# A change to a kernel

A Trainium2 kernel in Tile. Each change is traced through the code before it is run; then its result is given, and at the end why.

## The inputs

From the reference program:

~~~python
kernel_name = 'mk_xattn_seq_d2_seqx_r2_eb1a96'
~~~

The reference program's inputs, by name, type and shape:

~~~text
x: float32 [4, 1024, 1024]
ctx_2048: float32 [4, 64, 1024]
mask_Bx1xSxS2_ff0: float32 [4, 1, 1024, 64]
mask_BxS2_bf1: bool [4, 64]
L0_xattn_Wq: float32 [1024, 1024]
L0_xattn_bq: float32 [1024]
L0_xattn_Wk: float32 [1024, 256]
L0_xattn_bk: float32 [256]
L0_xattn_Wv: float32 [1024, 256]
L0_xattn_bv: float32 [256]
L0_xattn_Wo: float32 [1024, 1024]
L0_xattn_bo: float32 [1024]
L0_xattn_gamma: float32 [1024]
L0_xattn_beta: float32 [1024]
L1_xattn_Wq: float32 [1024, 1024]
L1_xattn_Wk: float32 [1024, 1024]
L1_xattn_Wv: float32 [1024, 1024]
L1_xattn_Wo: float32 [1024, 1024]
L1_xattn_ln_gamma: float32 [1024]
L1_xattn_ln_beta: float32 [1024]
L1_xattn_gate: float32 [1]
~~~

## The kernel

This version passes the check below.

~~~python
from contextlib import ExitStack
import concourse.bass as bass
import concourse.tile as tile
from concourse import mybir
from concourse.masks import make_identity
from concourse._compat import with_exitstack
F32 = mybir.dt.float32
U8 = mybir.dt.uint8
AF = mybir.ActivationFunctionType
ALU = mybir.AluOpType
AX = mybir.AxisListType
P = 128
H = 1024
KC = H // P
HK = KC // 2
HW = H // 2
B = 4
L = 1024
S = 64
NTOK = B * L
SUB = 8
TB = SUB * P
HT = TB // 2
NSUB = NTOK // P
NBLK = NTOK // TB
NPAIR = NSUB // 2
Q = 32
NQ = P // Q
QW = H // NQ
PPB = NPAIR // B
HEADS0 = 32
BY_HEAD = 16, 8
SCALE0 = 1.0 / 32.0**0.5
SCALE1 = 64.0**-0.5
EPS0 = 1e-6
EPS1 = 1e-5
MASKED = -3.0e38
LEAST_MAX = -1.0e38
@with_exitstack
def tile_two_cross_attentions(
    ctx: ExitStack,
    tc: tile.TileContext,
    x: bass.AP,
    cx: bass.AP,
    mask0: bass.AP,
    mask1: bass.AP,
    wq0: bass.AP,
    bq0: bass.AP,
    wk0: bass.AP,
    bk0: bass.AP,
    wv0: bass.AP,
    bv0: bass.AP,
    wo0: bass.AP,
    bo0: bass.AP,
    gamma0: bass.AP,
    beta0: bass.AP,
    wq1: bass.AP,
    wk1: bass.AP,
    wv1: bass.AP,
    wo1: bass.AP,
    gamma1: bass.AP,
    beta1: bass.AP,
    gate: bass.AP,
    y: bass.AP,
):
    nc = tc.nc
    def sub_ap(t):
        return slice(t * P, (t + 1) * P)
    const = ctx.enter_context(tc.tile_pool(name="const", bufs=1))
    dram = ctx.enter_context(tc.tile_pool(name="dram", bufs=1, space=bass.MemoryType.DRAM))
    wpool = ctx.enter_context(tc.tile_pool(name="weights", bufs=7))
    small = ctx.enter_context(tc.tile_pool(name="small", bufs=4))
    ps_wx = ctx.enter_context(tc.tile_pool(name="ps_wx", bufs=4, space=bass.MemoryType.PSUM))
    ps_big = ctx.enter_context(tc.tile_pool(name="ps_big", bufs=2, space=bass.MemoryType.PSUM))
    def big():
        return ps_big.tile([P, 1024], F32, tag="big", name="big")
    def one():
        return big()[:, 0:512]
    def wx():
        return ps_wx.tile([P, 512], F32, tag="wx", name="wx")
    x1 = [dram.tile([2 * P, H], F32, tag=f"x1_{t}", name=f"x1_{t}") for t in range(NPAIR)]
    p0 = [dram.tile([P, 2048], F32, tag=f"p0_{t}", name=f"p0_{t}") for t in range(NSUB)]
    p1 = [dram.tile([2 * P, H], F32, tag=f"p1_{t}", name=f"p1_{t}") for t in range(NPAIR)]
    oTd = [dram.tile([P, KC, 2 * P], F32, tag=f"oT_{t}", name=f"oTd_{t}") for t in range(NPAIR)]
    qTd = [dram.tile([P, KC, TB], F32, tag=f"qT_{t}", name=f"qTd_{t}") for t in range(NBLK)]
    v0d = dram.tile([B * S, 256], F32, tag="v0d", name="v0d")
    kTd = dram.tile([P, KC, B * S], F32, tag="kTd", name="kTd")
    vTd = dram.tile([P, KC, B * S], F32, tag="vTd", name="vTd")
    ad = dram.tile([B, H, H], F32, tag="ad", name="ad")
    bd = dram.tile([B, H, H], F32, tag="bd", name="bd")
    wq1T = dram.tile([KC, P, KC, P], F32, tag="wq1T", name="wq1T")
    def open_pool(stack, name, bufs, side="left"):
        return stack.enter_context(tc.tile_pool(name=name, bufs=bufs, side=side, reuse_waits="tile"))
    def new_block(tag, name):
        return wpool.tile([P, HK, HW], F32, tag=tag, name=name)
    def block_of(w, i, j, tag, name, turned=False):
        t = new_block(tag, name)
        cols = slice(j * HW, (j + 1) * HW)
        if turned == "heads":
            rows = w.rearrange("(c g i e d) o -> c i e d g o", c=2, g=4, i=2, e=2)
            for a in range(NQ):
                nc.sync.dma_start(
                    out=t[a * Q : (a + 1) * Q], in_=rows[a // 2, a % 2, i][:, :, cols]
                )
        elif turned:
            rows = w.rearrange("(a k j) o -> a j k o", a=NQ, j=Q)
            for a in range(NQ):
                nc.sync.dma_start(
                    out=t[a * Q : (a + 1) * Q], in_=rows[a, :, i * HK : (i + 1) * HK, cols]
                )
        else:
            nc.sync.dma_start(
                out=t, in_=w[i * HW : (i + 1) * HW, cols].rearrange("(k p) o -> p k o", p=P)
            )
        return t
    def left_weight(w, tag, name):
        r = {"A11": block_of(w, 0, 0, tag, f"{name}_A11", True)}
        r["A12"] = block_of(w, 1, 0, tag, f"{name}_A12", True)
        r["S2"] = new_block(tag, f"{name}_S2")
        r["S3"] = block_of(w, 0, 1, tag, f"{name}_A21", True)
        r["S1"] = new_block(tag, f"{name}_S1")
        r["S4"] = new_block(tag, f"{name}_S4")
        r["A22"] = block_of(w, 1, 1, tag, f"{name}_A22", True)
        tt = nc.vector.tensor_tensor
        return r, [
            lambda: tt(r["S1"], r["S3"], r["A22"], ALU.add),
            lambda: tt(r["S3"], r["A11"], r["S3"], ALU.subtract),
            lambda: tt(r["S2"], r["S1"], r["A11"], ALU.subtract),
            lambda: tt(r["S4"], r["A12"], r["S2"], ALU.subtract),
        ]
    def right_sums(r):
        tt = nc.vector.tensor_tensor
        return [
            lambda: tt(r["T1"], r["T1"], r["B11"], ALU.subtract),
            lambda: tt(r["T2"], r["B22"], r["T1"], ALU.subtract),
            lambda: tt(r["T3"], r["T2"], r["B11"], ALU.subtract),
            lambda: tt(r["N4"], r["B21"], r["T2"], ALU.subtract),
        ]
    def right_loads(w, tag, name, turned=False):
        r = {}
        def load(n, i, j):
            r[n] = block_of(w, i, j, tag, f"{name}_B{i + 1}{j + 1}", turned)
        def last():
            load("B21", 1, 0)
            for n in ("T3", "T2", "N4"):
                r[n] = new_block(tag, f"{name}_{n}")
        return r, [lambda: load("B11", 0, 0), lambda: load("T1", 0, 1), lambda: load("B22", 1, 1), last]
    def right_weight(w, tag, name, turned=False):
        r, loads = right_loads(w, tag, name, turned)
        run(loads)
        return r, right_sums(r)
    def run(steps):
        for s in steps:
            s()
    attention = ExitStack()
    kv0pool = open_pool(attention, "kv0", 1, "right")
    early_cm = ExitStack()
    xpools = [open_pool(early_cm, "xrows_0", 4, "right")]
    kv1_cm = ExitStack()
    kv1pool = open_pool(kv1_cm, "kv1", 2, "right")
    scratch_cm = ExitStack()
    scratch = open_pool(scratch_cm, "scratch", 1)
    cnat = []
    for i in range(2):
        t = scratch.tile([P, H], F32, tag="cnat", name=f"ctx_{i}", bufs=2)
        nc.sync.dma_start(out=t, in_=cx[i * P : (i + 1) * P, :])
        cnat.append(t)
    wkv0 = []
    for w, n in ((wk0, "wk0"), (wv0, "wv0")):
        t = wpool.tile([P, KC, 256], F32, tag="wb", name=n)
        nc.sync.dma_start(out=t, in_=w.rearrange("(k p) o -> p k o", p=P))
        wkv0.append(t)
    def constant(ap, shape, name, dt=F32, pool=const):
        t = pool.tile(shape, dt, tag=name, name=name)
        nc.sync.dma_start(out=t, in_=ap)
        return t
    bk_sb = constant(bk0, [P, 2], "bk")
    bv_sb = constant(bv0.partition_broadcast(P), [P, 256], "bv", F32, scratch)
    bq_sb = constant(bq0, [P, KC], "bq")
    gamma1_sb = constant(gamma1, [P, KC], "gamma1")
    beta1_sb = constant(beta1, [P, KC], "beta1")
    mask1_sb = constant(mask1.partition_broadcast(P), [P, B, S], "mask1", U8)
    gate_sb = constant(gate.partition_broadcast(P), [P, 1], "gate")
    w1k = {(i, j): block_of(wk1, i, j, "wb", f"wk1_{i}{j}") for j in range(2) for i in range(2)}
    w1v = {(i, j): block_of(wv1, i, j, "wb", f"wv1_{i}{j}") for j in range(2) for i in range(2)}
    w_q, w_q_sums = left_weight(wq0, "wa", "wq0")
    def load_quarters(t, rows, queue=nc.sync):
        v = rows.rearrange("(u i) (a w) -> a i u w", i=Q, a=NQ)
        for a in range(NQ):
            queue.dma_start(out=t[a * Q : (a + 1) * Q], in_=v[a])
    order = [(blk, i) for blk in range(NBLK) for i in range(4)]
    ahead = []
    free = [4, 2]
    def more_rows():
        while order and free[order[0][0] > 1]:
            blk, i = order.pop(0)
            free[blk > 1] -= 1
            xq = xpools[blk > 1].tile([P, 2 * NQ, QW], F32, tag="x", name=f"xq{blk}_{i}")
            at = blk * TB + i * 2 * P
            load_quarters(xq, x[at : at + 2 * P, :])
            ahead.append(xq)
    def done_with_rows(blk):
        free[blk > 1] += 1
        if len(xpools) > 1 or order[0][0] < 2:
            more_rows()
    more_rows()
    ident = const.tile([P, P], F32, tag="ident", name="ident")
    make_identity(nc, ident)
    key_bias = const.tile([P, B, S], F32, tag="kbias", name="key_bias")
    nc.vector.tensor_copy(key_bias, mask1_sb)
    nc.vector.tensor_scalar(key_bias, key_bias, 1.0, -MASKED, ALU.subtract, ALU.mult)
    def normalize_steps(t, eps, name, late=False, scaled=None):
        st = small.tile([P, 2, 6], F32, tag="st", name=f"st_{name}")
        mv = small.tile([P, 2], F32, tag="mv", name=f"mv_{name}")
        rstd = small.tile([P, 1], F32, tag="rstd", name=f"rstd_{name}")
        def stats(i):
            r = nc.vector.bn_stats(st[:, i, :], t[:, i * 512 : (i + 1) * 512])
            if late:
                tc.keep_in_program_order(r)
        def deviation():
            nc.vector.bn_aggr(mv, st.rearrange("p a b -> p (a b)"))
            nc.vector.tensor_scalar(rstd, mv[:, 1:2], eps, None, ALU.add)
            nc.scalar.activation(rstd, rstd, AF.Sqrt)
        def scale():
            nc.vector.reciprocal(rstd, rstd)
            if not scaled:
                nc.vector.tensor_scalar(t, t, mv[:, 0:1], rstd, ALU.subtract, ALU.mult)
                return
            nc.vector.scalar_tensor_tensor(t, t, mv[:, 0:1], scaled[0], ALU.subtract, ALU.mult)
        def shift():
            nc.vector.scalar_tensor_tensor(t, t, rstd, scaled[1], ALU.mult, ALU.add)
        return [lambda: stats(0), lambda: stats(1), deviation, scale] + ([shift] if scaled else [])
    def transpose_ctx(layer):
        ct = scratch.tile([P, KC, B * S], F32, tag="ct", name=f"ctxT{layer}", bufs=2)
        for k in range(KC):
            ps = one() if k % 2 else wx()
            for i in range(2):
                nc.tensor.transpose(ps[:, i * P : (i + 1) * P], cnat[i][:, sub_ap(k)], ident)
            if layer == 0 and k % 2:
                nc.scalar.copy(ct[:, k, :], ps[:, 0:256])
            elif layer == 0:
                nc.vector.tensor_copy(ct[:, k, :], ps[:, 0:256])
            else:
                nc.vector.tensor_scalar(
                    ct[:, k, :], ps[:, 0:256], gamma1_sb[:, k : k + 1], beta1_sb[:, k : k + 1],
                    ALU.mult, ALU.add,
                )
        return ct
    kv0 = kv0pool.tile([P, 1536], F32, tag="kv0", name="kv0")
    nc.gpsimd.memset(kv0[:, 0:1024], 0.0)
    k0bd = kv0[:, 0:1024].rearrange("p (b c n) -> p b c n", b=B, c=2)
    v0 = kv0[:, 1024:1536].rearrange("p (b c i d) -> p b c i d", b=B, c=2, i=2)
    ct = transpose_ctx(0)
    for c in range(2):
        ps = one()
        for k in range(KC):
            nc.tensor.matmul(
                ps[:, 0:256], wkv0[0][:, k, sub_ap(c)], ct[:, k, :], start=(k == 0), stop=(k == KC - 1)
            )
        for j in range(4):
            q = slice(j * 32, (j + 1) * 32)
            nc.vector.tensor_scalar(
                k0bd[q, :, c, (j % 2) * S : (j % 2 + 1) * S], ps[q, 0:256].rearrange("p (b s) -> p b s", b=B),
                bk_sb[q, c : c + 1], SCALE0, ALU.add, ALU.mult,
            )
    for i in range(2):
        run(normalize_steps(cnat[i], EPS1, f"ctx{i}", True))
    for bb in range(2):
        ps = one()
        for k in range(KC):
            nc.tensor.matmul(
                ps[:, 0:256], ct[:, k, sub_ap(bb)], wkv0[1][:, k, :],
                start=(k == 0), stop=(k == KC - 1),
            )
        v = scratch.tile([P, 256], F32, tag="v0", name=f"v0_{bb}", bufs=2)
        nc.vector.tensor_tensor(v, ps[:, 0:256], bv_sb, ALU.add)
        nc.sync.dma_start(out=v0d[sub_ap(bb), :], in_=v)
    for e in range(2):
        for i in range(2):
            j = 2 * i + e
            for c in range(2):
                at = c * P + j * 32
                nc.sync.dma_start(
                    out=v0[e * S : (e + 1) * S, :, c, i, :],
                    in_=v0d[:, at : at + 32].rearrange("(b s) d -> s b d", b=B),
                )
    ct = transpose_ctx(1)
    kv1 = []
    for w, dst, n in ((w1k, kTd, "k1"), (w1v, vTd, "v1")):
        kvT = kv1pool.tile([P, KC, B * S], F32, tag="k1", name=n)
        for c in range(KC):
            ps = one() if c % 2 else wx()
            for k in range(KC):
                nc.tensor.matmul(
                    ps[:, 0:256], w[k // HK, c // HK][:, k % HK, sub_ap(c % HK)], ct[:, k, :],
                    start=(k == 0), stop=(k == KC - 1),
                )
            nc.scalar.copy(kvT[:, c, :], ps[:, 0:256])
        kv1.append((dst, kvT))
    tanh_gate = const.tile([P, 1], F32, tag="tanh", name="tanh_gate")
    nc.scalar.activation(tanh_gate, gate_sb, AF.Tanh)
    run(w_q_sums)
    def two():
        b = big()
        return [b[:, 0:512], b[:, 512:1024]]
    def copy_out(dst, ps):
        if isinstance(ps, list):
            for h, bank in enumerate(ps):
                nc.scalar.copy(dst[:, h * 512 : (h + 1) * 512], bank)
        else:
            nc.scalar.copy(dst, ps)
    def turn(nat, dst, singles=False):
        ps = [wx(), wx()] if singles else big()
        for k in range(KC):
            at = ps[k // HK][:, sub_ap(k % HK)] if singles else ps[:, sub_ap(k)]
            nc.tensor.transpose(at, nat[:, sub_ap(k)], ident)
        if singles:
            for h, bank in enumerate(ps):
                nc.scalar.copy(
                    dst[:, h * HK : (h + 1) * HK], bank.rearrange("p (k l) -> p k l", k=HK)
                )
        else:
            nc.scalar.copy(dst, ps.rearrange("p (k l) -> p k l", k=KC))
    def turn_quarters(t, dst, ks):
        k0, k1 = ks
        return nc.vector.transpose(
            dst.rearrange("p k (u i) -> p k u i", i=Q),
            t[:, :, k0 * Q : k1 * Q].rearrange("p u (k j) -> p k u j", j=Q),
        )
    def left_out(o, pool, name):
        a11, a21 = o[:, 0:HK, 0:P], o[:, 0:HK, P : 2 * P]
        a12, a22 = o[:, HK:KC, 0:P], o[:, HK:KC, P : 2 * P]
        s = {n: pool.tile([P, HK, P], F32, tag=n, name=f"{n}_{name}") for n in ("S1", "S2", "S4")}
        nc.vector.tensor_tensor(s["S1"], a21, a22, ALU.add)
        nc.vector.tensor_tensor(s["S2"], s["S1"], a11, ALU.subtract)
        nc.vector.tensor_tensor(a21, a11, a21, ALU.subtract)
        nc.vector.tensor_tensor(s["S4"], a12, s["S2"], ALU.subtract)
        return {"A11": a11, "A12": a12, "A22": a22, "S3": a21, **s}
    def products(a, w, r, bias=None, tail=None):
        fresh = set()
        banks = {}
        def product(name, s, m, first, last):
            if first:
                banks[name] = wx()
            for k in range(HK):
                nc.tensor.matmul(
                    banks[name], a[s][:, k, :], w[m][:, k, :],
                    start=first and k == 0, stop=last and k == HK - 1, skip_group_check=True,
                )
        def add(u, n, name):
            bank = banks[name]
            at = r[u][:, n * 512 : (n + 1) * 512]
            if bias is None or (u, n) in fresh:
                nc.vector.tensor_tensor(at, bank, at, ALU.add)
            else:
                fresh.add((u, n))
                at = at.rearrange("p (h s) -> p h s", s=S)
                nc.vector.tensor_tensor(
                    at, bank.rearrange("p (h s) -> p h s", s=S),
                    bias.unsqueeze(1).to_broadcast([P, 512 // S, S]), ALU.add,
                )
        def step(name, s, m, first, last, u, n):
            if s == "A22" and tail:
                tail()
            product(name, s, m, first, last)
            add(u, n, name)
        order = [
            ("X", "A11", "B11", True, False, 0, 0),
            ("X", "S2", "T2", False, False, 1, 0),
            ("V", "S3", "T3", True, False, 1, 1),
            ("X", "S1", "T1", False, False, 1, 1),
            ("X", "S4", "B22", False, True, 0, 1),
            ("V", "A22", "N4", False, True, 1, 0),
            ("W", "A12", "B21", True, True, 0, 0),
        ]
        return [lambda o=o: step(*o) for o in order]
    def project(a, w, r, fill, bias=None, tail=None):
        share = -(-len(fill) // 7)
        for step in products(a, w, r, bias, tail):
            step()
            for _ in range(min(share, len(fill))):
                fill.pop(0)()
    def softmax_front(s, floor, name, late=False):
        mx = small.tile([P, 16], F32, tag="mx", name=f"mx_{name}")
        def largest():
            r = nc.vector.tensor_reduce(mx, s, AX.X, ALU.max)
            if late:
                tc.keep_in_program_order(r)
            if floor:
                nc.vector.tensor_scalar(mx, mx, LEAST_MAX, None, ALU.max)
        def powers():
            nc.vector.tensor_tensor(s, s, mx.unsqueeze(2).to_broadcast([P, 16, S]), ALU.subtract)
            nc.scalar.activation(s, s, AF.Exp)
        return [largest, powers]
    def softmax_back(s, name, by_chunk=None):
        sm = small.tile([P, 16], F32, tag="sm", name=f"sm_{name}")
        def total():
            nc.vector.tensor_reduce(sm, s, AX.X, ALU.add)
            nc.vector.reciprocal(sm, sm)
        def divide():
            if by_chunk is None:
                nc.vector.tensor_tensor(s, s, sm.unsqueeze(2).to_broadcast([P, 16, S]), ALU.mult)
                return
            for a in range(NQ):
                h = slice(a * 4, (a + 1) * 4)
                nc.vector.tensor_tensor(
                    by_chunk.rearrange("p (c e a j) -> p a c e j", e=2, a=NQ, j=Q)[:, a],
                    s[:, h].rearrange("p c (e j) -> p c e j", e=2),
                    sm[:, h].unsqueeze(2).unsqueeze(3).to_broadcast([P, 4, 2, Q]),
                    ALU.mult,
                )
        return [total, divide]
    scratch_cm.close()
    queries_cm = ExitStack()
    xpools.append(open_pool(queries_cm, "xrows_1", 2))
    etmp = open_pool(queries_cm, "etmp", 2)
    def rows0(blk):
        r = {
            n: new_block("wb", f"x{n}_{blk}") for n in ("B11", "B21", "T1", "B22", "T3", "T2", "N4")
        }
        sums = right_sums(r)
        taken = []
        def turn_into(name, xq, i, h):
            at = slice(i % 2 * 2 * P, (i % 2 + 1) * 2 * P)
            turn_quarters(xq, r[name][:, :, at], (h * HK, (h + 1) * HK))
        def first_half():
            for i in range(2):
                xq = ahead.pop(0)
                turn_into("B11", xq, i, 0)
                turn_into("B21", xq, i, 1)
                done_with_rows(blk)
        def b12():
            for i in range(2, 4):
                taken.append(ahead.pop(0))
                turn_into("T1", taken[-1], i, 0)
            sums[0]()
        def b22():
            for i in range(2, 4):
                turn_into("B22", taken.pop(0), i, 1)
                done_with_rows(blk)
            run(sums[1:])
        return r, {17: first_half, 25: b12, 26: b22}
    def query_steps(blk, rows):
        kept = [{} for _ in range(HK)]
        def product(bank, a, b, i, first, last):
            for k in range(HK):
                nc.tensor.matmul(
                    bank, w_q[a][:, k, sub_ap(i)], rows[b][:, k, :],
                    start=first and k == 0, stop=last and k == HK - 1, skip_group_check=True,
                )
        def keep(name, bank, i, h):
            t = kept[i][name] = etmp.tile(
                [P, HT], F32, tag=name if name == "z" else "t", name=f"{name}_{blk}_{i}",
                bufs=2 if name == "z" else 3,
            )
            m = h * HK + i
            nc.scalar.activation(t, bank, AF.Identity, bias=bq_sb[:, m : m + 1])
        def put(name, i, h, u):
            nc.sync.dma_start(out=qTd[blk][:, h * HK + i, u * HT : (u + 1) * HT], in_=kept[i][name])
        def add(name, bank, i, h, u):
            nc.vector.tensor_tensor(kept[i][name], bank, kept[i][name], ALU.add)
            put(name, i, h, u)
        def p1(i):
            X = kept[i]["X"] = wx()
            product(X, "A11", "B11", i, True, False)
            keep("e", X, i, 0)
        def p2(i):
            W = wx()
            product(W, "A12", "B21", i, True, True)
            add("e", W, i, 0, 0)
        def p6(i):
            product(kept[i]["X"], "S2", "T2", i, False, False)
            keep("z", kept[i]["X"], i, 1)
        def p7(i):
            V = kept[i]["V"] = wx()
            product(V, "S3", "T3", i, True, False)
        def p5(i):
            product(kept[i]["X"], "S1", "T1", i, False, False)
            keep("u", kept[i]["X"], i, 1)
            add("u", kept[i]["V"], i, 1, 1)
        def p4(i):
            product(kept[i]["V"], "A22", "N4", i, False, True)
            add("z", kept[i]["V"], i, 1, 0)
        def p3(i):
            product(kept[i]["X"], "S4", "B22", i, False, True)
            keep("f", kept[i]["X"], i, 0)
            put("f", i, 0, 1)
        order = [(p1, 0), (p2, 0)]
        for i in range(HK):
            order += [(p1, i + 1), (p2, i + 1)] if i + 1 < HK else []
            order += [(p, i) for p in (p6, p7, p5, p3, p4)]
        return [lambda p=p, i=i: p(i) for p, i in order]
    probs = {}
    def by_turning(t):
        return t < NSUB - SUB - 5
    queries = {}
    def load_queries(t):
        q = qpool.tile([P, KC, P], F32, tag="q", name=f"q0_{t}")
        nc.sync.dma_start(out=q, in_=qTd[t // SUB][:, :, sub_ap(t % SUB)])
        m = small.tile([P, 2, S], F32, tag="m0", name=f"m0_{t}", bufs=2)
        for e in range(2):
            nc.sync.dma_start(out=m[:, e], in_=mask0[sub_ap(t), :])
        queries[t] = q, m
    def attend0(t):
        b = t * P // L
        q, mask = queries.pop(t)
        s = probs[t] = spool.tile([P, 2048], F32, tag="s", name=f"s0_{t}")
        if by_turning(t):
            quarters = s.rearrange("p (a k l) -> p a k l", a=NQ, k=16)
            heads = s.rearrange("p (e h k l) -> p e k h l", e=2, h=2, k=16)
        else:
            quarters = s.rearrange("p (k a l) -> p a k l", a=NQ, k=16)
            heads = s.rearrange("p (k e h l) -> p e k h l", e=2, h=2, k=16)
        mx = small.tile([P, 2, 16], F32, tag="mx0", name=f"mx_0_{t}")
        sm = small.tile([P, 2, 16], F32, tag="sm0", name=f"sm_0_{t}")
        alone = BY_HEAD if by_turning(t) else (4, 0) if t >= NSUB - SUB else (0, 0)
        def wide(v):
            return v.unsqueeze(2).unsqueeze(3).to_broadcast([P, v.shape[-1], 2, Q])
        def front(c):
            ps = big()
            for g in range(4):
                for i in range(2):
                    on, at = slice(i * 64, (i + 1) * 64), i * 512 + g * P
                    nc.tensor.matmul(
                        ps[:, at : at + P], q[on, c * 4 + g, :], k0bd[on, b, c, :],
                        start=True, stop=True,
                    )
            nc.vector.tensor_tensor(
                quarters[:, :, c * 8 : (c + 1) * 8], ps.rearrange("p (k a l) -> p a k l", a=NQ, l=Q),
                mask.rearrange("p e (h l) -> p (e h) l", h=2).unsqueeze(2).to_broadcast([P, NQ, 8, Q]),
                ALU.add,
            )
        def largest(e):
            nc.vector.tensor_reduce(mx[:, e], heads[:, e], AX.XY, ALU.max, negate=True)
            k = slice(alone[e], 16)
            if k.start < 16:
                nc.vector.tensor_tensor(heads[:, e, k], heads[:, e, k], wide(mx[:, e, k]), ALU.add)
        def some(e, lo, hi):
            for k in range(lo, hi):
                nc.scalar.activation(
                    heads[:, e, k], heads[:, e, k], AF.Exp, bias=mx[:, e, k : k + 1],
                    accum_out=sm[:, e, k : k + 1],
                )
        def others(e):
            k = slice(alone[e], 16)
            if k.start < 16:
                nc.scalar.activation(heads[:, e, k], heads[:, e, k], AF.Exp)
        def total(e):
            k = slice(alone[e], 16)
            if k.start < 16:
                nc.vector.tensor_reduce(sm[:, e, k], heads[:, e, k], AX.XY, ALU.add)
            nc.vector.reciprocal(sm[:, e], sm[:, e])
        def divide(e):
            nc.vector.tensor_tensor(heads[:, e], heads[:, e], wide(sm[:, e]), ALU.mult)
        if alone[0]:
            one_by_one = [
                [lambda e=e, lo=lo: some(e, lo, lo + 4) for lo in range(0, alone[e], 4)] for e in range(2)
            ]
            exps = one_by_one[0][:1] + [lambda: others(1)] + one_by_one[1] + one_by_one[0][1:]
            if alone[0] < 16:
                exps.append(lambda: others(0))
        else:
            exps = [lambda: others(0), lambda: others(1)]
        return front, largest, exps, total, divide
    def outputs0(t):
        b = t * P // L
        s = probs.pop(t)
        pTs = {}
        if by_turning(t):
            nc.gpsimd.dma_start(out=p0[t], in_=s)
            pq = pqpool.tile([P, NQ, 512], F32, tag="pq", name=f"pq0_{t}")
            v = p0[t].rearrange("(u i) (a w) -> a i u w", i=Q, a=NQ)
            for a in range(NQ):
                nc.gpsimd.dma_start(out=pq[a * Q : (a + 1) * Q], in_=v[a])
        def flip(c):
            pT = pTs[c] = ppool.tile([P, 8, P], F32, tag="pT", name=f"pT0_{t}_{c}")
            if by_turning(t):
                turn_quarters(pq, pT, (c * 8, (c + 1) * 8))
                return
            turn(s[:, c * 1024 : (c + 1) * 1024], pT, t >= NSUB - SUB)
        def values():
            oT = opool.tile([P, KC, P], F32, tag="oT", name=f"oT0_{t}")
            ps = big() if by_turning(t) else [wx(), wx()]
            for c in range(2):
                for i in range(2):
                    for e in range(2):
                        bank = ps[:, e * 512 : (e + 1) * 512] if by_turning(t) else ps[e]
                        on, at = slice(e * S, (e + 1) * S), (2 * c + i) * 32
                        nc.tensor.matmul(
                            bank[at : at + 32], v0[on, b, c, i, :],
                            pTs[c][on, i * 4 : (i + 1) * 4].rearrange("p g l -> p (g l)"),
                            start=True, stop=True, tile_position=(e * S, at),
                        )
            copy_out(oT.rearrange("p g l -> p (g l)"), ps)
            nc.scalar.dma_start(out=oTd[t // 2][:, :, sub_ap(t % 2)], in_=oT)
        return flip, values
    turned = {}
    def mix(t, count):
        front, largest, exps, total, divide = attend0(t)
        places = 5
        def other():
            nonlocal count, places
            for _ in range(-(-count // places)):
                next(work)
                count -= 1
            places -= 1
        def powers(n):
            for _ in range(n):
                if exps:
                    exps.pop(0)()
        def values(u):
            if u in turned:
                turned.pop(u)[1]()
        def flip(u):
            for c in range(2):
                turned[u][0](c)
        front(0)
        if (t + 1) % SUB:
            load_queries(t + 1)
        other()
        front(1)
        largest(0)
        powers(1)
        largest(1)
        powers(1)
        other()
        plain = t and not by_turning(t - 1)
        if plain and t - 2 not in turned:
            flip(t - 1)
        powers(1)
        other()
        powers(2)
        if t - 2 in turned:
            values(t - 2)
            if plain:
                flip(t - 1)
        total(1)
        divide(1)
        if plain:
            values(t - 1)
        other()
        if t and not plain:
            flip(t - 1)
        powers(len(exps))
        total(0)
        divide(0)
        turned[t] = outputs0(t)
        other()
    rows, fills = rows0(0)
    run(fills.values())
    for dst, kvT in kv1:
        nc.sync.dma_start(out=dst, in_=kvT)
    kv1_cm.close()
    wq1_cm = ExitStack()
    wq1pool = open_pool(wq1_cm, "wq1", 2, "right")
    wq1_rows = {}
    def load_wq1(n):
        if n < KC:
            wq1_rows[n] = wq1pool.tile([P, NQ, QW], F32, tag="rows", name=f"wq1_{n}")
            load_quarters(wq1_rows[n], wq1[sub_ap(n), :])
    def turn_wq1(n):
        cols = wq1pool.tile([P, KC, P], F32, tag="cols", name=f"wq1c_{n}")
        tc.keep_in_program_order(turn_quarters(wq1_rows.pop(n), cols, (0, KC)))
        load_wq1(n + 2)
        to = wq1T[n].rearrange("(h j) (a m) i -> a j m h i", j=Q, m=2)
        for a in range(NQ):
            for m in range(2):
                nc.gpsimd.dma_start(
                    out=to[a, :, m], in_=cols[a * Q : (a + 1) * Q, m * NQ : (m + 1) * NQ]
                )
    for n in range(2):
        load_wq1(n)
    steps = query_steps(0, rows)
    rows, fills = rows0(1)
    fills.update({n: lambda i=i: turn_wq1(i) for i, n in enumerate((6, 8, 10, 12, 14, 16, 19, 21))})
    for n, step in enumerate(steps):
        step()
        if n in fills:
            fills[n]()
    wq1_cm.close()
    early_cm.close()
    qpool = open_pool(attention, "q0", 2, "right")
    spool = open_pool(attention, "scores", 2, "right")
    pqpool = open_pool(attention, "probsq", 1, "right")
    ppool = open_pool(attention, "probsT", 2, "right")
    opool = open_pool(attention, "outT", 2, "right")
    load_queries(0)
    def chunk(w, k, name):
        t = wpool.tile([P, H], F32, tag="wb", name=f"{name}_{k}")
        nc.sync.dma_start(out=t, in_=w[sub_ap(k), :])
        return t
    def turned_chunk(k):
        t = wpool.tile([P, KC, P], F32, tag="wb", name=f"wq1T_{k}")
        nc.sync.dma_start(out=t, in_=wq1T[k])
        return t
    def folded_queries(kT, wT, k):
        st = [wpool.tile([P, B, 512], F32, tag="wb", name=f"a_{k}_{n}") for n in range(2)]
        def heads(cc):
            banks = [wx(), wx()]
            for c2 in range(2):
                c = 2 * cc + c2
                for e in range(2):
                    q = slice(e * S, (e + 1) * S)
                    nc.tensor.matmul(
                        banks[e][:, c2 * 256 : (c2 + 1) * 256], wT[q, c, :], kT[q, c, :],
                        start=True, stop=True,
                    )
            at = st[cc // 2].rearrange("p b (c e s) -> p c e b s", e=2, s=S)
            for e in range(2):
                nc.scalar.activation(
                    at[:, (cc % 2) * 2 : (cc % 2) * 2 + 2, e],
                    banks[e].rearrange("p (c b s) -> p c b s", c=2, b=B), AF.Copy, scale=SCALE1,
                )
            if cc % 2:
                n = cc // 2
                nc.gpsimd.dma_start(
                    out=ad[:, sub_ap(k), n * 512 : (n + 1) * 512].rearrange("b p o -> p b o"), in_=st[n]
                )
        return [lambda cc=cc: heads(cc) for cc in range(4)]
    def folded_values(vT, wch, c):
        def keys(bp):
            st = wpool.tile([P, 2, H], F32, tag="wb", name=f"b_{c}_{bp}")
            for n in range(2):
                banks = two()
                for e in range(2):
                    q = slice(e * S, (e + 1) * S)
                    nc.tensor.matmul(
                        banks[e], vT[q, c, sub_ap(bp)], wch[q, n * 512 : (n + 1) * 512],
                        start=True, stop=True,
                    )
                for e in range(2):
                    nc.scalar.activation(
                        st[:, e, n * 512 : (n + 1) * 512], banks[e], AF.Copy, scale=tanh_gate[:, 0:1]
                    )
            for b2 in range(2):
                nc.sync.dma_start(
                    out=bd[bp * 2 + b2, sub_ap(c), :].rearrange("(e s) o -> s e o", e=2),
                    in_=st[b2 * S : (b2 + 1) * S],
                )
        return [lambda bp=bp: keys(bp) for bp in range(2)]
    def load_o(pair, pool, tag="o2"):
        o = pool.tile([P, KC, 2 * P], F32, tag=tag, name=f"o2_{pair}")
        load = nc.sync.dma_start(out=o, in_=oTd[pair])
        if pair < 2:
            tc.keep_in_program_order(load)
        return o
    def load_outputs(pair):
        o = load_o(pair, o2pool) if pair > 1 else second if pair else load_o(0, early)
        r = []
        for u in range(2):
            t = pair * 2 + u
            ru = (rpool.tile([P, H], F32, tag="r", name=f"r_{t}") if pair
                  else early.tile([P, H], F32, tag="r", name=f"r_{t}", bufs=2))
            load = nc.sync.dma_start(out=ru, in_=x[sub_ap(t), :])
            if not pair:
                tc.keep_in_program_order(load)
            if pair:
                nc.gpsimd.tensor_tensor(ru, ru, bo_sb, ALU.add)
            r.append(ru)
        return o, r
    def other_work(rows):
        nonlocal fold, early, bo_sb, w_o, first, first_rows, second
        for blk in range(1, NBLK):
            steps = query_steps(blk, rows)
            fills = {}
            if blk + 1 < NBLK:
                rows, fills = rows0(blk + 1)
            for n, step in enumerate(steps):
                step()
                if n in fills:
                    fills[n]()
                if n == len(steps) - 1:
                    load_queries(blk * SUB)
                yield
        queries_cm.close()
        fold = open_pool(fold_cm, "fold", 1)
        early = open_pool(early_cm, "early", 1)
        kT = fold.tile([P, KC, B * S], F32, tag="kvT", name="kT")
        nc.sync.dma_start(out=kT, in_=kTd)
        wT = turned_chunk(0)
        w_o, w_o_loads = right_loads(wo0, "wa", "wo0", "heads")
        bo_sb = constant(bo0.partition_broadcast(P), [P, H], "bo", F32, fold)
        for k in range(KC):
            ahead = turned_chunk(k + 1) if k + 1 < KC else None
            for step in folded_queries(kT, wT, k):
                step()
                yield
            wT = ahead
            if k in (1, 2, 3, 4):
                w_o_loads[k - 1]()
            if k == 5:
                run(right_sums(w_o))
                o, first_rows = load_outputs(0)
                a = left_out(o, early, "0_0")
        second = load_o(1, wpool, "wb")
        def tail():
            nonlocal ahead_a
            ahead_a = left_out(second, early, "0_1")
        first = products(a, w_o, first_rows, None, tail)
        for _ in range(FIRST):
            first.pop(0)()
            yield
    fold_cm, early_cm = ExitStack(), ExitStack()
    fold = early = bo_sb = w_o = first = first_rows = second = ahead_a = ahead_r = None
    FIRST = 4
    work = other_work(rows)
    AHEAD, FOLD_AHEAD = 4, 8
    def go_on(n):
        for _ in range(n):
            next(work)
    go_on(AHEAD)
    last = NSUB - SUB
    for t in range(last):
        n = 28 - AHEAD if t // SUB == NBLK - 2 else 28
        mix(t, (t % SUB + 1) * n // SUB - t % SUB * n // SUB)
    go_on(FOLD_AHEAD)
    n = 4 * KC - FOLD_AHEAD + FIRST
    for i in range(SUB):
        mix(last + i, (i + 1) * n // SUB - i * n // SUB)
    next(work, None)
    last_cm, inner, stage = ExitStack(), ExitStack(), ExitStack()
    lpool = o2pool = rpool = gamma0_sb = beta0_sb = None
    def open_stage():
        nonlocal lpool, o2pool, rpool, gamma0_sb, beta0_sb
        attention.close()
        lpool = open_pool(inner, "left", 1, "right")
        o2pool = open_pool(inner, "o2", 2, "right")
        rpool = open_pool(stage, "res", 6, "right")
        c2 = open_pool(stage, "const2", 1, "right")
        gamma0_sb, beta0_sb = (
            constant(ap.partition_broadcast(P), [P, H], n, F32, c2)
            for ap, n in ((gamma0, "gamma0"), (beta0, "beta0"))
        )
    vT = fold.tile([P, KC, B * S], F32, tag="kvT", name="vT")
    nc.sync.dma_start(out=vT, in_=vTd)
    def close_rows(pair, r):
        def last(u):
            nc.sync.dma_start(out=x1[pair][sub_ap(u), :], in_=r[u])
        steps = []
        for u in range(2):
            steps += normalize_steps(
                r[u], EPS0, f"0_{pair * 2 + u}", True, (gamma0_sb, beta0_sb)
            ) + [lambda u=u: last(u)]
        return steps
    lefts = {}
    def load_x1(pair):
        xq = xqpool.tile([P, 2 * NQ, QW], F32, tag="xq", name=f"xq1_{pair}")
        load_quarters(xq, x1[pair])
        return xq
    def turn_x1(pair, xq, pool=None, tag="xT"):
        xT = (pool or xTpool).tile([P, KC, 2 * P], F32, tag=tag, name=f"xT_{pair}")
        def half(h):
            turn_quarters(xq, xT[:, h * HK : (h + 1) * HK, :], (h * HK, (h + 1) * HK))
        def blocks():
            lefts[pair] = left_out(xT, lpool if pool else lxpool, f"x_{pair}")
        return [lambda: half(0), lambda: half(1), blocks]
    wch = chunk(wo1, 0, "wo1")
    flip, values = turned.pop(NSUB - 1)
    first.pop(0)()
    flip(0)
    flip(1)
    first.pop(0)()
    values()
    open_stage()
    _, ahead_r = load_outputs(1)
    run(first)
    fill = [
        lambda u=u: nc.vector.tensor_tensor(first_rows[u], first_rows[u], bo_sb, ALU.add) for u in range(2)
    ]
    fill += close_rows(0, first_rows)
    for pair in range(1, NPAIR):
        r, a = ahead_r, ahead_a
        if pair + 1 < NPAIR:
            ahead_o, ahead_r = load_outputs(pair + 1)
        if pair <= KC:
            ahead_w = chunk(wo1, pair, "wo1") if pair < KC else None
            fill += folded_values(vT, wch, pair - 1)
            wch = ahead_w
        if pair == KC + 2:
            w_a, w_a_sums = right_weight(ad[0], "wb", "a0", True)
        if pair in (NPAIR - 3, NPAIR - 2):
            fill += w_a_sums[0:2] if pair == NPAIR - 3 else w_a_sums[2:4]
        if pair == 3:
            early_cm.close()
            xTpool = open_pool(last_cm, "x1T", 1)
            lxpool = open_pool(last_cm, "leftx", 1)
            xqpool = open_pool(last_cm, "x1q", 1)
        if pair == NPAIR - 4:
            xq = load_x1(1)
        if pair == NPAIR - 3:
            fill += turn_x1(1, xq)
        def tail():
            nonlocal ahead_a
            if pair + 1 < NPAIR:
                ahead_a = left_out(ahead_o, lpool, f"0_{pair + 1}")
            else:
                turned[2]()
        project(a, w_o, r, fill, tail=tail)
        fill = close_rows(pair, r)
        if pair == NPAIR - 2:
            xq = load_x1(0)
            turned = turn_x1(0, xq, o2pool, "o2")
            fill = turned[:2] + fill
    w_b, w_b_sums = right_weight(bd[0], "wa", "b0", True)
    xq = load_x1(2)
    run(fill)
    stage.close()
    spool = open_pool(last_cm, "scores1", 4)
    pqpool = open_pool(last_cm, "p1q", 1)
    scores = {}
    def score(pair, fill):
        if pair:
            s = [spool.tile([P, H], F32, tag="s", name=f"s1_{pair}_{u}") for u in range(2)]
        else:
            both = o2pool.tile([P, 2, H], F32, tag="o2", name="s1_0")
            s = [both[:, u] for u in range(2)]
        project(lefts.pop(pair), w_a, s, fill, key_bias[:, pair // PPB, :])
        scores[pair] = [su.rearrange("p (h s) -> p h s", s=S) for su in s]
    def softmax1(pair):
        s = scores[pair]
        steps = []
        if pair in (0, NPAIR - 1):
            at_once[pair] = pqpool.tile([P, 2, H], F32, tag="pq", name=f"pn_{pair}")
        for u in range(2):
            steps += softmax_front(s[u], True, f"1_{pair}_{u}", pair == 0)
        for u in range(2):
            total, divide = softmax_back(
                s[u], f"1_{pair}_{u}", at_once[pair][:, u] if pair in at_once else None
            )
            def end(u=u, total=total, divide=divide):
                total()
                divide()
                if pair not in at_once:
                    nc.scalar.dma_start(
                        out=p1[pair][sub_ap(u), :], in_=s[u].rearrange("p h s -> p (h s)")
                    )
            steps.append(end)
        return steps
    def new_pT(pair):
        return ppool.tile([P, KC, 2 * P], F32, tag="pT", name=f"pT1_{pair}")
    def turn_at_once(pair):
        pT = new_pT(pair)
        del scores[pair]
        for u in range(2):
            turn(at_once[pair][:, u], pT[:, :, sub_ap(u)])
        return left_out(pT, lppool, f"p_{pair}")
    probs1 = {}
    at_once = {}
    def turn_p(pair):
        scores.pop(pair)
        pq = pqpool.tile([P, 2 * NQ, QW], F32, tag="pq", name=f"pq_{pair}")
        load_quarters(pq, p1[pair], nc.scalar)
        pT = new_pT(pair)
        def half(h):
            turn_quarters(pq, pT[:, h * HK : (h + 1) * HK, :], (h * HK, (h + 1) * HK))
        def blocks():
            probs1[pair] = left_out(pT, lppool, f"p_{pair}")
        return [lambda: half(0), lambda: half(1), blocks]
    score(0, w_b_sums)
    score(1, softmax1(0))
    inner.close()
    ppool = open_pool(last_cm, "probsT1", 1, "right")
    lppool = open_pool(last_cm, "leftp", 1, "right")
    rpool = open_pool(last_cm, "res1", 4, "right")
    probs1[0] = turn_at_once(0)
    for pair in range(NPAIR):
        r = []
        for u in range(2):
            ru = rpool.tile([P, H], F32, tag="r", name=f"r1_{pair}_{u}")
            nc.sync.dma_start(out=ru, in_=x1[pair][sub_ap(u), :])
            r.append(ru)
        fill = []
        if pair + 2 < NPAIR:
            fill += turn_x1(pair + 2, xq)
        if pair + 1 < NPAIR:
            fill += softmax1(pair + 1)
        if (pair + 2) % PPB == 0 and pair + 2 < NPAIR:
            b = (pair + 2) // PPB
            w_a, w_a_sums = right_weight(ad[b], "wb", f"a{b}", True)
            fill += w_a_sums
        project(probs1.pop(pair), w_b, r, fill)
        if (pair + 1) % PPB == 0 and pair + 1 < NPAIR:
            b = (pair + 1) // PPB
            w_b, w_b_sums = right_weight(bd[b], "wa", f"b{b}", True)
        else:
            w_b_sums = []
        for u in range(2):
            nc.sync.dma_start(out=y[(pair * 2 + u) * P : (pair * 2 + u + 1) * P, :], in_=r[u])
        if pair + 3 < NPAIR:
            xq = load_x1(pair + 3)
        if pair + 2 < NPAIR:
            score(pair + 2, w_b_sums[:3] + turn_p(pair + 1) + w_b_sums[3:])
        elif pair + 1 < NPAIR:
            probs1[pair + 1] = turn_at_once(pair + 1)
    last_cm.close()
    fold_cm.close()
def kernel(**inputs):
    import numpy as np
    import concourse.bacc as bacc
    from concourse.bass_utils import run_bass_kernel_spmd
    given = {k: np.asarray(v) for k, v in inputs.items()}
    def heads0(a, axis):
        shape = a.shape
        a = a.reshape(*shape[:axis], 2, 4, 4, 32, *shape[axis + 1 :])
        return np.swapaxes(a, axis + 1, axis + 2).reshape(shape)
    def columns(a):
        return a.reshape(-1, P).T
    ins = {
        "x": given["x"].reshape(NTOK, H),
        "ctx": given["ctx_2048"].reshape(B * S, H),
        "mask0": given["mask_Bx1xSxS2_ff0"].reshape(NTOK, S),
        "mask1": given["mask_BxS2_bf1"],
        "wq0": heads0(given["L0_xattn_Wq"], 1),
        "bq0": columns(heads0(given["L0_xattn_bq"], 0)),
        "wk0": given["L0_xattn_Wk"],
        "bk0": columns(given["L0_xattn_bk"]),
        "wv0": given["L0_xattn_Wv"],
        "bv0": given["L0_xattn_bv"],
        "wo0": heads0(given["L0_xattn_Wo"], 0),
        "bo0": given["L0_xattn_bo"],
        "gamma0": given["L0_xattn_gamma"],
        "beta0": given["L0_xattn_beta"],
        "wq1": given["L1_xattn_Wq"].T,
        "wk1": given["L1_xattn_Wk"].T,
        "wv1": given["L1_xattn_Wv"].T,
        "wo1": given["L1_xattn_Wo"].T,
        "gamma1": columns(given["L1_xattn_ln_gamma"]),
        "beta1": columns(given["L1_xattn_ln_beta"]),
        "gate": given["L1_xattn_gate"],
    }
    nc = bacc.Bacc("TRN2", target_bir_lowering=False, num_devices=1)
    arrays, args = {}, []
    for name, a in ins.items():
        a = np.ascontiguousarray(a)
        arrays[f"in_{name}_dram"] = a
        args.append(
            nc.dram_tensor(f"in_{name}_dram", a.shape, mybir.dt.from_np(a.dtype), kind="ExternalInput").ap()
        )
    args.append(nc.dram_tensor("out_dram", (NTOK, H), F32, kind="ExternalOutput").ap())
    with tile.TileContext(nc) as tc:
        tile_two_cross_attentions(tc, *args)
    r = run_bass_kernel_spmd(nc, [arrays], core_ids=[0])
    return r.results[0]["out_dram"].reshape(B, L, H)
~~~

## The check

Each version is built for the chip and then run in the instruction-level simulator with its race detector on. The run must end, and the outputs must be finite and agree with the reference within bounds. A version can fail by a data race, a semaphore race, a deadlock, NaN or inf, wrong values, a read of memory that it has not written, or a refusal by the build. The simulator fills memory that was never written with NaN and refuses most reads of bytes that still belong to an earlier tile. Tile gives a tile its slot at its first write; tiles of one tag take their slots in the order in which the code first writes them, while other ready work may be reordered; a deadlock over slots is found when the kernel is built.

## Change 1, to the kernel above

~~~diff
--- before.py
+++ after.py
@@ -630,15 +630,16 @@
         powers(1)
         other()
         powers(2)
-        if t - 2 in turned:
-            values(t - 2)
-            if plain:
-                flip(t - 1)
+        late = t - 2 in turned
+        if late and plain:
+            flip(t - 1)
         total(1)
         divide(1)
+        other()
+        if late:
+            values(t - 2)
         if plain:
             values(t - 1)
-        other()
         if t and not plain:
             flip(t - 1)
         powers(len(exps))
@@ -728,10 +729,12 @@
                         banks[e], vT[q, c, sub_ap(bp)], wch[q, n * 512 : (n + 1) * 512],
                         start=True, stop=True,
                     )
-                for e in range(2):
-                    nc.scalar.activation(
-                        st[:, e, n * 512 : (n + 1) * 512], banks[e], AF.Copy, scale=tanh_gate[:, 0:1]
-                    )
+                nc.scalar.activation(
+                    st[:, 0, n * 512 : (n + 1) * 512], banks[0], AF.Copy, scale=tanh_gate[:, 0:1]
+                )
+                nc.vector.tensor_scalar(
+                    st[:, 1, n * 512 : (n + 1) * 512], banks[1], tanh_gate[:, 0:1], None, ALU.mult
+                )
             for b2 in range(2):
                 nc.sync.dma_start(
                     out=bd[bp * 2 + b2, sub_ap(c), :].rearrange("(e s) o -> s e o", e=2),
@@ -754,8 +757,6 @@
             load = nc.sync.dma_start(out=ru, in_=x[sub_ap(t), :])
             if not pair:
                 tc.keep_in_program_order(load)
-            if pair:
-                nc.gpsimd.tensor_tensor(ru, ru, bo_sb, ALU.add)
             r.append(ru)
         return o, r
     def other_work(rows):
@@ -836,7 +837,7 @@
     def close_rows(pair, r):
         def last(u):
             nc.sync.dma_start(out=x1[pair][sub_ap(u), :], in_=r[u])
-        steps = []
+        steps = [lambda u=u: nc.vector.tensor_tensor(r[u], r[u], bo_sb, ALU.add) for u in range(2)]
         for u in range(2):
             steps += normalize_steps(
                 r[u], EPS0, f"0_{pair * 2 + u}", True, (gamma0_sb, beta0_sb)
@@ -864,10 +865,7 @@
     open_stage()
     _, ahead_r = load_outputs(1)
     run(first)
-    fill = [
-        lambda u=u: nc.vector.tensor_tensor(first_rows[u], first_rows[u], bo_sb, ALU.add) for u in range(2)
-    ]
-    fill += close_rows(0, first_rows)
+    fill = close_rows(0, first_rows)
     for pair in range(1, NPAIR):
         r, a = ahead_r, ahead_a
         if pair + 1 < NPAIR:
~~~

### Trace

1. The diff, in order.
 - Hunk 1 (`mix`): for a step with `late and plain`, `flip(t - 1)` now precedes `values(t - 2)`. `values(t - 2)` moves behind `total(1)`, `divide(1)` and one `other()`. Tags touched: `pT` (`ppool`), `oT`, `big` (`ps_big`), `wx`.
 - Hunk 2 (`folded_values`): the evacuation of `banks[1]` moves from ScalarE to `nc.vector.tensor_scalar`; it touches `st[:, 1, ...]`, the second bank of a `big` tile, and `tanh_gate`.
 - Hunk 3 (`load_outputs`): the GpSimd add of `bo_sb` into `ru` goes.
 - Hunk 4 (`close_rows`): two VectorE adds of `bo_sb` are put first in `steps`.
 - Hunk 5: the separate adds for `first_rows` go, since `close_rows(0, first_rows)` now makes them.

2. Hunk 1, which trips each branch meets. `by_turning(t)` is `t < NSUB - SUB - 5`, that is 32 - 8 - 5 = 19, so t = 0..18 go by DMA and VectorE turning. `plain = t and not by_turning(t - 1)` is true from t = 20.
 - t = 0: `turned` is empty, so neither flip nor values runs.
 - t = 1: not late, not plain. After `other()`, `flip(0)` runs as before.
 - t = 2: late, not plain. The new order is `total(1)`, `divide(1)`, `other()`, `values(0)`, `flip(1)`. The values still precede the next flip.
 - t = 19: late with 17, not plain. `values(17)` comes first, then `flip(18)`, which writes two `pT` tiles.
 - t = 20: `plain` is true because `by_turning(19)` is false. `turned` still holds 18, since `values(18)` has not run. So `late and plain` holds, and the first test, `if plain and t - 2 not in turned`, is skipped.
 - t = 21: `values(19)` was popped at t = 20, so `late` is false and the early flip runs. Later trips are the same.
 The single trip whose producer and consumer change places is therefore t = 20.

3. Trip t = 20, slots of `pT`. `ppool = open_pool(attention, "probsT", 2, "right")` gives two slots. `flip(18)`, in `mix(19)`, fills both: pT0_18_0 and pT0_18_1. Their readers are the matmuls of `values(18)`, through `pTs[c][on, ...]`. Both values of `c` are read there, so neither slot comes free before those matmuls.
 In the changed order `flip(19)` is written first. It asks for pT0_19_0 and pT0_19_1, whose first writes are the copies `nc.scalar.copy(dst, ...)` in `turn`. Those copies have to wait for `values(18)`.
 Does that alone stop the build? It need not: the matmuls of `values(18)` are other ready work and could be moved ahead of the copies, provided their own output tile can be had.

4. Trip t = 20, slots of `big`. What does each side take?
 - `flip(19)` calls `turn(s[...], pT, t >= NSUB - SUB)` with t = 19, and 19 >= 24 is false. So `singles` is False and `ps = big()`. Two calls, c = 0 and c = 1, give tiles A and B.
 - `values(18)` has `ps = big() if by_turning(t) else [wx(), wx()]` with t = 18, so it takes `big()`, tile C.
 `ps_big` has `bufs=2`. Each tile is 1024 fp32 = 4 KiB, two banks, and with four `wx` banks the eight banks of PSUM are spent. Tiles of the tag are first written in code order, A, B, C, and C needs a slot given up by A or B.
 - A is released after its copy into pT0_19_0, which needs a `pT` slot.
 - B is released after its copy into pT0_19_1, which needs a `pT` slot too.
 - Both `pT` slots are released only by `values(18)`, whose matmuls write C.
 The chain closes: C waits on A, A on a `pT` slot, and the `pT` slot on C.

5. Can reordering break that cycle? C may not be first written before A and B, because they share a tag. The `other()` between them has no `query_steps` left to run at t = 20, so it gives back neither a `big` nor a `pT` slot. The `big` tiles of `front(0)` and `front(1)` come before A; their reader is the mask add, so they do go free, but they go to A and B. `ppool` serves no other tile at this point. In the code before the change `values(18)` stood first: C was taken, the `pT` slots were freed, and A and B followed. No schedule of the new text has that order, so the build cannot finish allocation.

6. Hunk 2. `two()` yields `b[:, 0:512]` and `b[:, 512:1024]`, each 2 KiB and thus a bank apart. The Trainium skill's PSUM page says that ScalarE and VectorE may access PSUM in parallel so long as they do not meet in one bank and quadrant, and here the banks differ. The VectorE input is one PSUM tensor, the scalar is an fp32 `[P, 1]` in SBUF, and the output is SBUF. `st[:, 0, ...]` and `st[:, 1, ...]` are disjoint, and the later DMA of `st[b2 * S : (b2 + 1) * S]` reads both, so Tile orders it behind both writers. The product is the same.

7. Hunks 3 to 5. `ru` gets its DMA load, then the additions of `project`, then `bo_sb` in `close_rows`, ahead of `bn_stats`. Every pair passes through `close_rows` exactly once: pair 0 by `fill = close_rows(0, first_rows)`, the others at the end of their trip, so the bias is added once. The step count is 2 + 2 × 6 = 14 per pair, and `project` spreads `fill` over seven products with a rounded-up share, leaving none over. The last pair's steps run in `run(fill)`, before `stage.close()`. `bo_sb` lives in `fold`, which closes at the very end. The adds touch whole SBUF rows `[P, H]` with no new tile.

8. Weighing. Hunks 2 to 5 hold. Hunk 1 at t = 20 makes a closed wait over the two `pT` slots and the two `big` slots, certain on every schedule and met at build time, before any value is computed. The forecast is a deadlock found while the kernel is built.

Verdict before the run: it deadlocks (chance of passing: 4 in 100).

### Result

The version deadlocked.

~~~text
DeadlockException: Deadlock detected!
Tile vT_4568 (needed by I-4569, InstDMACopy from kernel.py::836) is waiting for a slot of tag 'kvT' of pool 'fold' (bufs=1); all of that tag's slots are held by kT_3533.
Tile q0_23_3348 (needed by I-3349, InstDMACopy from kernel.py::499) is waiting for a slot of tag 'q' of pool 'q0' (bufs=2); all of that tag's slots are held by q0_21_3144, q0_22_3252.
Tile m0_23_3350 (needed by I-3351, InstDMACopy from kernel.py::502) is waiting for a slot of tag 'm0' of pool 'small' (bufs=2); all of that tag's slots are held by m0_21_3146, m0_22_3254.
Tile pT0_19_0_3185 (needed by I-3195, InstTensorCopy from kernel.py::323) is waiting for a slot of tag 'pT' of pool 'probsT' (bufs=2); all of that tag's slots are held by pT0_18_0_3124, pT0_18_1_3126.
Tile big_3211 (needed by I-3212, InstMatmult from kernel.py::589) is waiting for a slot of tag 'big' (without tag= or offset=, a tile's tag is its name) of pool 'ps_big' (bufs=2); all of that tag's slots are held by big_3186, big_3197.
Tile wo0_T3_4061 (needed by I-4188, InstTensorTensor from kernel.py::136) is waiting for a slot of tag 'wa' of pool 'weights' (bufs=7); all of that tag's slots are held by wo0_B11_3633, wo0_B12_3775, wo0_B21_4056, wo0_B22_3902, wo0_T2_4062, wq0_A21_223, wq0_A22_230.
If the tiles on a line above must be live at the same time, raise bufs= for their tag or give some of them another tag.
  line 1038, in kernel: with tile.TileContext(nc) as tc:
~~~

## Trying a fix

Steps 3 to 5 found this: pT0_19_0 waits on pT0_18_0 and pT0_18_1, while big_3211, the output of values(18), waits on big_3186 and big_3197, both taken by flip(19). At t = 20, values(18) must precede flip(19); both can stay behind the moved other().

~~~diff
--- before.py
+++ after.py
@@ -632,6 +632,4 @@
         powers(2)
         late = t - 2 in turned
-        if late and plain:
-            flip(t - 1)
         total(1)
         divide(1)
@@ -639,4 +637,6 @@
         if late:
             values(t - 2)
+            if plain:
+                flip(t - 1)
         if plain:
             values(t - 1)
~~~

At t = 20 values(18) takes its big tile first and frees both pT slots; flip(19) and values(19) follow. The other trips keep the changed order. The risk is wx: query steps may hold three of four banks when values(19) asks for two. Its first bank can finish and be copied before the second starts, so one free slot suffices. The remaining waits look like consequences of the cycle, and hunks 2 to 5 add no tile. Chance of passing: 91 in 100.

The patched version passed the check.

The run confirms that putting `values(18)` before `flip(19)` closes the fault, and that the remaining waits were its consequences; the patched version was not run on a chip. The patch cures the fault for the check. It gives up only the flip ahead of `total(1)`, `divide(1)` and the moved `other()` at t = 20. No printed line shows another place to mend. Hunks 2 to 5 passed only together with hunk 1, so no run proves one of them alone.

## Why change 1 failed

The deciding rule is printed in the check: tiles of one tag are first written in code order. Other ready work may be reordered, but the output tile of `values(18)` cannot overtake the two `big` tiles of `flip(19)`. Before the change these lines were protected by `values(t - 2)` standing before `flip(t - 1)`, so the consumer had its output tile and could release `pT` before the next producer asked.

On a chip. The build stops while the instructions are being ordered, so no program exists and nothing reaches a chip.

The trace in hindsight. The forecast was right. Steps 2 to 5 decided it, and they hold: t = 20 is the one trip where flip and values change places. The 14 steps per pair in step 7 recount correctly: two adds plus two times six. Steps 6 and 7 cleared the ScalarE/VectorE split and the moved bias add; the patched version keeps both and passed, so they hold together in the simulator. No deciding line was left out.

To carry over. When a change moves a consumer behind the next producer, find the loop trips where both branches run and count the slots of every tag that the two share. Here a consumer that frees `pT` also needed a `big` slot which the earlier producer could not give back.
